# A change to a kernel

A Trainium2 kernel in raw Bass. Each change is traced through the code before it is run; then its result is given, and at the end why.

## The inputs

From the reference program:

~~~python
kernel_name = 'mk_perceiver_d1_seqx_r2_e82a37'
~~~

The reference program's inputs, by name, type and shape:

~~~text
x: float32 [2, 128, 512]
ctx_1024: float32 [2, 2048, 512]
L0_xattn_Wq: float32 [512, 512]
L0_xattn_bq: float32 [512]
L0_xattn_Wkv: float32 [512, 1024]
L0_xattn_bkv: float32 [1024]
L0_xattn_Wo: float32 [512, 512]
L0_xattn_bo: float32 [512]
L0_attn_Wq: float32 [512, 512]
L0_attn_Wk: float32 [512, 512]
L0_attn_Wv: float32 [512, 512]
L0_attn_Wo: float32 [512, 512]
L0_attn_bo: float32 [512]
L0_ffn_weight: float32 [512, 512]
L0_ffn_bias: float32 [512]
~~~

## The kernel

This version passes the check below. Parts that the changes do not touch are left out, as marked.

~~~python
import numpy as np
import concourse.bass as bass
from concourse import mybir
from contextlib import ExitStack
F32 = mybir.dt.float32
F32R = mybir.dt.float32r
I32 = mybir.dt.int32
ALU = mybir.AluOpType
ACT = mybir.ActivationFunctionType
AX = mybir.AxisListType
P = 128
B, TQ, E = 2, 128, 512
TK = 2048
H, D = 16, 32
C = E // P
HG = P // D
UK = 512
UT = UK // P
PAIRS = TK // UK
UNITS = B * PAIRS
SLOTS = UT * C
QSCALE = float(D) ** -0.5
LN_EPS = 1e-5
LH = 4
GG = C - 1
HALF = 64
GW = GG * P
NEG = -3.0e38
QB = 32
FP6_MAX = 7.5
ROUND = 1.5 * 2.0 ** 20
PIECES = {0: ("K", 0), 1: None, 2: ("V", 0), 3: None,
          4: ("T", 0), 5: ("K", 1), 6: ("V", 1), 7: None, 8: ("T", 1), 9: ("K", 2),
          10: ("V", 2), 11: ("T", 2), 12: ("K", 3), 13: ("V", 3), 14: ("T", 3), 15: None}
PER_UNIT = 12
HI_PER_UNIT = 12
PRO_PIECES = 16
PRO_HI = 16
def pieces_of(first_slot, last_slot, transposes, done):
    number, split = done
    out = {}
    for s in range(first_slot, last_slot):
        piece = PIECES[s]
        if piece is None or (piece[0] == "T" and not transposes):
            continue
        out[s] = (piece[0], piece[1], number, split)
        number += 1
        split += {"T": 1, "K": 2, "V": 0}[piece[0]]
    return out
HEAD = pieces_of(0, C, True, (0, 0))
REST = pieces_of(C, SLOTS, True, (2, 2))
REST_NO_T = pieces_of(C, SLOTS, False, (2, 2))
T_END = REST[14][2] + 1
LAST_PIECES = 2 + len(REST_NO_T)
QUANT_STEPS = 2
QUANT_SLOTS = {(UNITS - 2 + n // SLOTS, n % SLOTS): QUANT_STEPS * (n - C) for n in range(C, C + 26)}
WEIGHT_T_SLOTS = {1: 0, 2: 1, 9: 2, 15: 3}
WEIGHT_T_OUT_SLOTS = {3: 0, 4: 1, 10: 2, 15: 3}
OUT_SLOT, ADD_SLOT, NORM_SLOT, NORM_T_OUT_SLOT = 4, 9, 11, 13
CROSS_SLOTS, NORM_T_SLOT, LOCAL_SLOT, GLOBAL_SLOT = (6, 8), 12, 14, 15
def at(u, per_unit, base):
    return base if u is None else u * (2 * per_unit) + base
def q_part(q, rows, j):
    cols = slice((j % 2) * TQ, (j % 2 + 1) * TQ)
    return q[rows, :, :, j // 2, cols].rearrange("p b m q -> p (b m) q")
def q_pair(q, rows, pair):
    return q[rows, :, :, pair].rearrange("p b m n -> p (b m) n")
def flat3(a):
    return a.rearrange("p a b -> p (a b)")
def flat5(t):
    return t[:].rearrange("p a b c d -> p (a b c d)").bitcast(F32)
TAIL_SIGNALS = (
# ... lines 73 to 97 left out
    "dots",
    "dots_masked",
    "dots_exp",
    "dots_soft",
    "dots_T",
    "dots_T_out",
    "loc_done",
    "loc_out",
    "self_proj",
    "w_quant",
    "w_T",
    "w_T_out",
    "quantised",
    "quant_T",
    "quant_T_out",
    "ffn_done",
    "final",
    "stored",
)
def perceiver_block(nc, x, ctx_in, xWq, xbq, xWkv, xbkv, xWo, xbo, aWq, aWk, aWv, aWo, abo, fW, fb, out):
    cx = ExitStack()
    with cx:
        def sb(name, shape, dt=F32):
            return cx.enter_context(nc.sbuf_tensor(name, shape, dt))
        def pb(name):
            return cx.enter_context(nc.psum_tensor(name, [P, 512], F32))
        def sem(name):
            return cx.enter_context(nc.semaphore(name))
        raw = sb("raw", [P, UT, E])
        kT = sb("kT", [P, 2, C, 2, UK], F32R)
        v = sb("v", [P, 2, UT, E])
        vn = sb("vn", [P, 2, E])
        ex = sb("ex", [P, 2, H, TQ])
        wkv_hi = sb("wkv_hi", [P, C, 2 * E], F32R)
        wkv_lo = sb("wkv_lo", [P, C, 2 * E], F32R)
        q_hi = sb("q_hi", [P, B, C, 2, 2 * TQ], F32R)
        q_lo = sb("q_lo", [P, B, C, 2, 2 * TQ], F32R)
        xt = sb("xt", [P, B, E])
        xn = sb("xn", [P, B, E])
        wo = sb("wo", [P, C, E])
        outT = sb("outT", [P, B, C, TQ])
        bias_rows = sb("bias_rows", [P, 4, E])
        ident = sb("ident", [P, P])
        causal = sb("causal", [P, P])
# ... lines 142 to 144 left out
        rsums = sb("rsums", [P, 2, H])
        bk_col = sb("bk_col", [P, C])
        bq_col = sb("bq_col", [P, C])
        stats = sb("stats", [P, B, 6])
        mv = sb("mv", [P, B, 2])
        var_eps = sb("var_eps", [P, B])
        rstd = sb("rstd", [P, B])
        minus_half = sb("minus_half", [P, B])
        small = sb("small", [P, 8, 32])
        quant_y = sb("quant_y", [P, E])
        with ExitStack() as until_projected:
            ctxT_hi, ctxT_lo = (
                until_projected.enter_context(nc.sbuf_tensor(name, [P, 2, C, UK], F32R)) for name in ("ctxT_hi", "ctxT_lo"))
        def flat(t):
            return t.rearrange("p a b c -> p (a b c)") if len(t.shape) == 4 else t.rearrange("p a b -> p (a b)")
        wkv_raw = flat(ex[:]).rearrange("p (c n) -> p c n", c=C)
        wq = v[:, 1]
        xnT = flat(vn[:]).rearrange("p (c b q) -> p c b q", c=C, b=B)
        qs = outT
        ctxT_hi_place, ctxT_lo_place = (sb(name, [P, 2, C, E]) for name in ("ctxT_hi_place", "ctxT_lo_place"))
        aWq_sb, aWk_sb, aWv_sb, aWo_sb = ctxT_hi_place[:, 0], ctxT_lo_place[:, 0], ctxT_hi_place[:, 1], ctxT_lo_place[:, 1]
        wdT = v[:, 0]
        normT = outT
        raw_f, wo_f, xn_f, v_f, vn_f = flat(raw[:]), flat(wo[:]), flat(xn[:]), flat(v[:, 1]), flat(vn[:])
        ex_f = ex[:].rearrange("p t h q -> p (t h q)")
        gq, gq_e, gk_e, gk = (v_f[:, n * GW:(n + 1) * GW] for n in range(4))
        gqT = v_f[:, 4 * GW:5 * GW].rearrange("p (m n) -> p m n", m=GG)
        dots_sb = ex_f[:, 0:1024].rearrange("p (b j k) -> p b j k", j=LH, b=B)
        dotsT = ex_f[:, 1024:2048].rearrange("p (b j k) -> p b j k", j=LH, b=B)
        attnT = ex_f[:, 2048:3072].rearrange("p (m b q) -> p m b q", m=C, b=B)
        kvm = ex_f[:, 3072:3072 + B * GW].rearrange("p (b m n) -> p b m n", b=B, m=GG)
        gv = vn_f[:, 0:GG * (P + 1)].rearrange("p (m n) -> p m n", m=GG)
        lq, lk, lv = (xn[:, :, n * P:(n + 1) * P] for n in range(3))
        score = [pb(f"score{m}") for m in range(C)]
        proj = [pb(f"proj{n}") for n in range(2)]
# ... lines 180 to 197 left out
        fw_loaded = sem("fw_loaded")
        aw_loaded = {n: sem(f"aw{n}_loaded") for n in "qkvo"}
# ... lines 200 to 214 left out
        piece = sem("piece")
        hi = sem("hi")
        drained = sem("drained")
        scored = sem("scored")
        maxed = sem("maxed")
        exped = sem("exped")
        summed = sem("summed")
        scaled = sem("scaled")
        mixed = sem("mixed")
        dve_step = sem("dve_step")
        done = {n: sem(n) for n in TAIL_SIGNALS}
        ctx_rows = ctx_in.rearrange("b (i p t) e -> i b p t e", p=P, t=UT)
        def weight(w):
            return w.rearrange("(c p) n -> p c n", p=P)
        block = cx.enter_context(nc.Block())
        @block.sync
        def _(sp):
            sp.dma_start(raw[:], ctx_rows[0, 0]).then_inc(ctx_loaded, 16)
            sp.dma_start(xt[:], x.rearrange("b p e -> p b e")).then_inc(x_loaded, 16)
            sp.dma_start(wq, weight(xWq)).then_inc(wq_loaded, 16)
            for n, row in enumerate((xbkv[E:2 * E], xbo, abo, fb)):
                sp.dma_start(bias_rows[:, n], row.partition_broadcast(P)).then_inc(rows_loaded, 16)
            sp.wait_ge(piece, C)
            sp.dma_start(raw[:], ctx_rows[0, 1]).then_inc(ctx_loaded, 16)
            sp.dma_start(wo[:], weight(xWo)).then_inc(wo_loaded, 16)
            sp.wait_ge(piece, 3 * C)
            sp.dma_start(raw[:], ctx_rows[1, 0]).then_inc(ctx_loaded, 16)
            sp.wait_ge(piece, PRO_PIECES + T_END)
            sp.dma_start(raw[:], ctx_rows[1, 1]).then_inc(ctx_loaded, 16)
            with sp.Fori(2, PAIRS) as i:
                for b in range(B):
                    sp.wait_ge(piece, i * (2 * PER_UNIT) + (PRO_PIECES + PER_UNIT * (b - 3) + T_END))
                    sp.dma_start(raw[:], ctx_rows[bass.ds(i, 1), b].rearrange("o p t e -> (o p) t e")
                                 ).then_inc(ctx_loaded, 16)
            sp.wait_ge(piece, PRO_PIECES + PER_UNIT * (UNITS - 3) + T_END)
            sp.dma_start(raw[:], weight(fW)).then_inc(fw_loaded, 16)
            sp.wait_ge(piece, PRO_PIECES + PER_UNIT * (UNITS - 2))
            sp.dma_start(aWq_sb, weight(aWq)).then_inc(aw_loaded["q"], 16)
            sp.dma_start(aWk_sb, weight(aWk)).then_inc(aw_loaded["k"], 16)
            sp.wait_ge(piece, PRO_PIECES + PER_UNIT * (UNITS - 2) + LAST_PIECES)
            sp.dma_start(aWv_sb, weight(aWv)).then_inc(aw_loaded["v"], 16)
            sp.dma_start(aWo_sb, weight(aWo)).then_inc(aw_loaded["o"], 16)
            for b in range(B):
                sp.wait_ge(done["final"], b + 1)
                sp.dma_start(out[b], xt[:, b]).then_inc(done["stored"], 16)
            sp.wait_ge(done["stored"], 16 * B)
        @block.gpsimd
        def _(pool):
            nc.gpsimd.memset(ident[:], 0.0).then_inc(consts, 1)
            nc.gpsimd.memset(minus_half[:], -0.5).then_inc(consts, 1)
            nc.gpsimd.memset(causal[:], 0.0).then_inc(consts, 1)
            nc.gpsimd.memset(blocks[:], 1.0).then_inc(consts, 1)
            pool.wait_ge(consts, 4)
            nc.gpsimd.affine_select(out=ident[:], in_=ident[:], compare_op=ALU.not_equal, fill=1.0, base=0,
                                    pattern=[[-1, P]], channel_multiplier=1).then_inc(consts, 1)
            nc.gpsimd.memset(flat5(q_hi), 0.0).then_inc(q_zero, 1)
            pool.wait_ge(var_first, B)
            nc.gpsimd.tensor_tensor(rstd[:], var_eps[:], minus_half[:], ALU.pow).then_inc(rstd_first, 1)
            nc.gpsimd.memset(flat5(q_lo), 0.0).then_inc(q_zero, 1)
            nc.gpsimd.affine_select(out=causal[:], in_=causal[:], compare_op=ALU.is_ge, fill=NEG, base=0,
                                    pattern=[[-1, P]], channel_multiplier=1).then_inc(consts, 1)
            nc.gpsimd.affine_select(out=blocks[:], in_=blocks[:], compare_op=ALU.is_ge, fill=0.0, base=0,
                                    pattern=[[-D, HG], [0, D]], channel_multiplier=1).then_inc(consts, 1)
            pool.wait_ge(consts, 7)
            nc.gpsimd.affine_select(out=blocks[:], in_=blocks[:], compare_op=ALU.is_ge, fill=0.0, base=D - 1,
                                    pattern=[[D, HG], [0, D]], channel_multiplier=-1).then_inc(consts, 1)
            def add_bias(n, b):
                nc.gpsimd.tensor_tensor(xt[:, b], xt[:, b], bias_rows[:, n], ALU.add).then_inc(done["bias_added"], 1)
            def power(b, n):
                pool.wait_ge(done["var_ready"], n)
                nc.gpsimd.tensor_tensor(rstd[:, b:b + 1], var_eps[:, b:b + 1], minus_half[:, b:b + 1], ALU.pow
                                        ).then_inc(done["rstd_tail"], 1)
            def scale(b, t, count):
                pool.wait_ge(summed, count)
                nc.gpsimd.tensor_tensor(
                    vn[:, t % 2].rearrange("p (h d) -> p h d", h=H), v[:, b, t].rearrange("p (h d) -> p h d", h=H),
                    rsums[:, t % 2].unsqueeze(2).to_broadcast([P, H, D]), ALU.mult).then_inc(scaled, 1)
            pool.wait_ge(xn_ready, B)
            pool.wait_ge(rows_loaded, 16 * 4)
            for b in range(B):
                add_bias(1, b)
            with pool.Fori(0, PAIRS - 1) as i:
                for b in range(B):
                    for t in range(UT):
                        scale(b, t, i * (2 * UT) + (UT * b + t + 1))
            for t in range(UT):
                scale(0, t, UT * (UNITS - 2) + t + 1)
            for t in range(2):
                scale(1, t, UT * (UNITS - 1) + t + 1)
            power(0, 1)
            scale(1, 2, UT * (UNITS - 1) + 3)
            pool.wait_ge(done["norm_ready"], 1)
            add_bias(2, 0)
            scale(1, 3, UT * UNITS)
            pool.wait_ge(mixed, B + UT * UNITS)
            nc.gpsimd.memset(gv[:, :, P:P + 1], 1.0).then_inc(done["attn_zero"], 1)
            nc.gpsimd.memset(attnT[:, 1:, :, 0:HALF], 0.0).then_inc(done["attn_zero"], 1)
            power(1, 2)
            pool.wait_ge(done["norm_ready"], 2)
            add_bias(2, 1)
            for b in range(B):
                power(b, B + b + 1)
                pool.wait_ge(done["norm_ready"], B + b + 1)
                add_bias(3, b)
        @block.scalar
        def _(act):
            act.dma_start(wkv_raw[:, :, 0:E], weight(xWkv)[:, :, 0:E]).then_inc(wkv_loaded[0], 16)
            act.dma_start(bq_col[:], xbq.rearrange("(m p) -> p m", p=P), allow_slow_non_contiguous=True
                          ).then_inc(cols_loaded, 16)
            act.dma_start(bk_col[:], xbkv[0:E].rearrange("(m p) -> p m", p=P), allow_slow_non_contiguous=True
                          ).then_inc(cols_loaded, 16)
            act.dma_start(wkv_raw[:, :, E:], weight(xWkv)[:, :, E:]).then_inc(wkv_loaded[1], 16)
            def split_weight(n):
                act.wait_ge(wkv_loaded[n // C], 16)
                cols = slice(n * P, (n + 1) * P)
                nc.scalar.activation(wkv_hi[:, :, cols], wkv_raw[:, :, cols], ACT.Copy).then_inc(w_hi, 1)
            def split_T(c, par, bank, count):
                act.wait_ge(piece, count)
                nc.scalar.activation(ctxT_hi[:, par, c], bank[:], ACT.Copy).then_inc(hi, 1)
            def split_K(m, par, bank, count):
                act.wait_ge(piece, count)
                for pair in range(2):
                    rows = slice(pair * 2 * D, (pair + 1) * 2 * D)
                    nc.scalar.activation(kT[rows, par, m, pair], bank[rows], ACT.Identity,
                                         bias=bk_col[rows, m:m + 1]).then_inc(hi, 1)
# ... lines 340 to 351 left out
            for n in range(C, 2 * C):
                split_weight(n)
            act.wait_ge(bq_ready, 1)
            for m in range(C):
                act.wait_ge(q_done, 2 * (m // 2) + 2)
                nc.scalar.activation(qs[:, :, m], score[2 + m // 2][:, (m % 2) * 256:(m % 2) * 256 + 256]
                                     .rearrange("p (b q) -> p b q", b=B), ACT.Identity,
                                     bias=bq_col[:, m:m + 1], scale=QSCALE).then_inc(q_out, 1)
            for c in range(C):
                split_T(c, 1, proj[c % 2], 2 * C + c + 1)
            act.wait_ge(q_out, C)
            act.wait_ge(q_zero, 2)
            for j in range(HG):
                rows = slice(D * j, D * j + D)
                nc.scalar.activation(q_part(q_hi, rows, j), qs[rows].rearrange("p b m q -> p (b m) q"), ACT.Copy
                                     ).then_inc(q_split, 1)
            act.wait_ge(q_split, HG)
            nc.scalar.activation(q_pair(q_hi, slice(2 * D, P), 0), q_pair(q_hi, slice(0, 2 * D), 0).bitcast(F32),
                                 ACT.Copy).then_inc(q_copied, 1)
            def attention(u, uc, b, slots, pieces):
                for s in slots:
                    t, m = divmod(s, C)
                    act.wait_ge(maxed, at(u, SLOTS, SLOTS * uc + s + 1))
                    if m == 0 and not (u is None and uc == 0 and t == 0):
                        act.wait_ge(mixed, at(u, UT, B + UT * uc + t - 1))
                    for j in range(HG):
                        h = HG * m + j
                        ins = nc.scalar.activation(ex[:, t % 2, h], score[m][:, j * TQ:(j + 1) * TQ], ACT.Exp,
                                                   bias=negmax[:, m, j:j + 1], accum_out=sums[:, t % 2, h:h + 1])
                    ins.then_inc(exped, 1)
                    if s in pieces and pieces[s][0] != "V":
                        kind, c, number, _ = pieces[s]
                        split = split_K if kind == "K" else split_T
                        split(c, 1 - b if kind == "K" else b, proj[number % 2],
                              at(u, PER_UNIT, PRO_PIECES + PER_UNIT * uc + number + 1))
                    if u is None and uc == UNITS - 1:
                        if s in WEIGHT_T_OUT_SLOTS:
                            r = WEIGHT_T_OUT_SLOTS[s]
                            act.wait_ge(done["w_T"], r + 1)
                            if r == 0:
                                act.wait_ge(scaled, UT * (UNITS - 1))
                            nc.scalar.activation(wdT[:, :, r * P:(r + 1) * P],
                                                 proj[r % 2][:].rearrange("p (c o) -> p c o", c=C),
                                                 ACT.Copy).then_inc(done["w_T_out"], 1)
            def local_out(b):
                act.wait_ge(done["local_done"], b + 1)
                nc.scalar.activation(lq[:, b], local_bank[b][:, 0:P], ACT.Copy, scale=QSCALE
                                     ).then_inc(done["local_out"], 1)
                nc.scalar.activation(xn[:, b, P:3 * P], local_bank[b][:, P:3 * P], ACT.Copy
                                     ).then_inc(done["local_out"], 1)
            attention(None, 0, 0, range(0, C), HEAD)
            with act.Fori(0, PAIRS - 1) as i:
# ... lines 404 to 409 left out
            def local_exp(b):
                act.wait_ge(done["dots_masked"], b + 1)
                for j in range(LH):
                    g = LH * b + j
                    ins = nc.scalar.activation(dots_sb[:, b, j], dots_sb[:, b, j], ACT.Exp,
                                               bias=small[:, 4, g:g + 1], accum_out=small[:, 5, g:g + 1])
                ins.then_inc(done["dots_exp"], 1)
            def dots_T_out(b):
                act.wait_ge(done["dots_T"], b + 1)
                nc.scalar.activation(dotsT[:, b].rearrange("p j k -> p (j k)"), dotsT_bank[b][:], ACT.Copy
                                     ).then_inc(done["dots_T_out"], 1)
            local_out(0)
            local_exp(0)
            local_out(1)
            act.wait_ge(done["gq_shifted"], 1)
            nc.scalar.activation(gq_e, gq, ACT.Exp).then_inc(done["gq_exp"], 1)
            local_exp(1)
            act.wait_ge(done["gk_min"], 1)
            nc.scalar.activation(gk_e, gk_e, ACT.Exp).then_inc(done["gk_exp"], 1)
            dots_T_out(0)
# ... lines 430 to 444 left out
        def _(pe):
            def transposed(c, par, bank, raw_wait):
                if c == 0:
                    pe.wait_ge(ctx_loaded, raw_wait)
                for t in range(UT):
                    ins = nc.tensor.transpose(bank[:, t * P:(t + 1) * P], raw[:, t, c * P:(c + 1) * P], ident[:])
                ins.then_inc(piece, 1)
            def keys(m, par, bank, last_chunk=None):
                for c in range(C):
                    if last_chunk is not None and c == C - 1:
                        pe.wait_ge(drained, last_chunk)
                    w = slice(m * P, (m + 1) * P)
                    nc.tensor.matmul(proj[bank][:], wkv_hi[:, c, w], ctxT_hi[:, par, c], start=c == 0, stop=False)
                    nc.tensor.matmul(proj[bank][:], wkv_hi[:, c, w], ctxT_lo[:, par, c], start=False, stop=False)
                    ins = nc.tensor.matmul(proj[bank][:], wkv_lo[:, c, w], ctxT_hi[:, par, c],
                                           start=False, stop=c == C - 1)
                ins.then_inc(piece, 1)
            def values(t, par, bank):
                for c in range(C):
                    k = slice(t * P, (t + 1) * P)
                    nc.tensor.matmul(proj[bank][:], ctxT_hi[:, par, c, k], wkv_hi[:, c, E:], start=c == 0, stop=False)
                    nc.tensor.matmul(proj[bank][:], ctxT_hi[:, par, c, k], wkv_lo[:, c, E:], start=False, stop=False)
                    ins = nc.tensor.matmul(proj[bank][:], ctxT_lo[:, par, c, k], wkv_hi[:, c, E:],
                                           start=False, stop=c == C - 1)
                ins.then_inc(piece, 1)
# ... lines 470 to 473 left out
            def first_keys(m):
                pe.wait_ge(w_ready, m + 1)
                pe.wait_ge(drained, C + m - 1)
                keys(m, 0, m % 2)
# ... lines 478 to 503 left out
            def mix(b, t, count):
                pe.wait_ge(scaled, count)
                for m in range(C):
                    for j in range(HG):
                        h = HG * m + j
                        ins = nc.tensor.matmul(att[b][D * j:D * j + D, m * TQ:(m + 1) * TQ],
                                               vn[:, t % 2, h * D:(h + 1) * D], ex[:, t % 2, h],
                                               start=False, stop=True, skip_group_check=True)
                ins.then_inc(mixed, 1)
            def attention(u, uc, b, slots, pieces):
                for s in slots:
                    t, m = divmod(s, C)
                    if s >= C or not (u is None and uc == 0):
                        pe.wait_ge(exped, at(u, SLOTS, SLOTS * uc + s - C + 1))
                    k = slice(t * P, (t + 1) * P)
                    for pair in range(2):
# ... lines 520 to 524 left out
                    if s in pieces:
                        kind, c, number, _ = pieces[s]
                        pe.wait_ge(drained, at(u, PER_UNIT, PRO_PIECES + PER_UNIT * uc + number - 1))
                        if kind == "K":
                            keys(c, 1 - b, number % 2,
# ... lines 530 to 532 left out
                        else:
                            transposed(c, b, proj[number % 2], at(u, 16, 16 * (uc + 3)))
                    if u is None and uc == UNITS - 1:
                        beside_last_unit(s)
                    if m == C - 1 and not (u is None and uc == 0 and t == 0):
                        before = (t - 1) % UT
                        mix(b if t else 1 - b, before, at(u, UT, UT * uc + t))
            def beside_last_unit(s):
                if s in WEIGHT_T_SLOTS:
                    r = WEIGHT_T_SLOTS[s]
                    pe.wait_ge(done["w_quant"], r + 1)
                    pe.wait_ge(drained, PRO_PIECES + PER_UNIT * (UNITS - 2) + LAST_PIECES)
                    if r >= 2:
                        pe.wait_ge(done["w_T_out"], r - 1)
                    for c in range(C):
                        ins = nc.tensor.transpose(proj[r % 2][:, c * P:(c + 1) * P],
                                                  raw[:, r, c * P:(c + 1) * P], ident[:])
                    ins.then_inc(done["w_T"], 1)
                if s in CROSS_SLOTS:
                    half = CROSS_SLOTS.index(s)
                    cross(0, range(half * C // 2, (half + 1) * C // 2))
                if s == NORM_T_SLOT:
                    transpose_rows(0)
                if s == LOCAL_SLOT:
                    for n in "qkv":
                        pe.wait_ge(aw_loaded[n], 16)
                    pe.wait_ge(done["w_T_out"], 3)
                    local(0)
                if s == GLOBAL_SLOT:
                    global_part(0, gq_bank, 1, aWq_sb, "gq_done")
            def cross(b, groups):
                pe.wait_ge(wo_loaded, 16)
                pe.wait_ge(done["out_rows"], b + 1)
                for m in groups:
                    ins = nc.tensor.matmul(cross_bank[b][:], outT[:, b, m], wo[:, m], start=m == 0, stop=m == C - 1)
                if m == C - 1:
                    ins.then_inc(done["cross_proj"], 1)
            def transpose_rows(b):
                pe.wait_ge(done["norm_ready"], b + 1)
                for c in range(C):
                    ins = nc.tensor.transpose(normT_bank[b][:, c * P:(c + 1) * P], xn[:, b, c * P:(c + 1) * P], ident[:])
                ins.then_inc(done["norm_T"], 1)
            def local(b):
                pe.wait_ge(done["norm_T_out"], b + 1)
                for n, w in enumerate((aWq_sb, aWk_sb, aWv_sb)):
                    for c in range(C):
                        tokens, dims = normT[:, b, c], w[:, c, 0:P]
                        lhsT, rhs = (tokens, dims) if n == 2 else (dims, tokens)
                        ins = nc.tensor.matmul(local_bank[b][:, n * P:(n + 1) * P], lhsT, rhs,
                                               start=c == 0, stop=c == C - 1)
                ins.then_inc(done["local_done"], 1)
            def global_part(b, bank, half, w, signal):
                for c in range(C):
                    ins = nc.tensor.matmul(bank[b * HALF:(b + 1) * HALF, 0:GW],
                                           normT[:, b, c, half * HALF:(half + 1) * HALF], w[:, c, P:],
                                           start=c == 0, stop=c == C - 1)
                ins.then_inc(done[signal], 1)
# ... lines 590 to 598 left out
            def dots(b):
                pe.wait_ge(done["local_out"], 2 * b + 2)
                for j in range(LH):
                    ins = nc.tensor.matmul(dots_bank[j][:, b * TQ:(b + 1) * TQ], lq[D * j:D * j + D, b],
                                           lk[D * j:D * j + D, b], start=True, stop=True)
                ins.then_inc(done["dots"], 1)
            def transpose_dots(b):
                pe.wait_ge(done["dots_soft"], b + 1)
                pe.wait_ge(done["dots_masked"], B)
                for j in range(LH):
                    ins = nc.tensor.transpose(dotsT_bank[b][:, j * P:(j + 1) * P], dots_sb[:, b, j], ident[:])
                ins.then_inc(done["dots_T"], 1)
# ... lines 611 to 650 left out
            pe.wait_ge(done["attn_zero"], 2)
            pe.wait_ge(aw_loaded["o"], 16)
            for b in range(B):
                for m in (1, 2, 3, 0):
# ... lines 655 to 668 left out
        def _(dve):
            steps = [0]
            def link(ins):
                steps[0] += 1
                ins.then_inc(dve_step, 1)
                dve.wait_ge(dve_step, steps[0])
            def variance(b):
                link(nc.vector.bn_stats(stats[:, b], xt[:, b]))
                link(nc.vector.bn_aggr(mv[:, b], stats[:, b]))
                return nc.vector.tensor_scalar(var_eps[:, b:b + 1], mv[:, b, 1:2], LN_EPS, None, ALU.add)
            def normalise(b):
                return nc.vector.tensor_scalar(xn[:, b], xt[:, b], mv[:, b, 0:1], rstd[:, b:b + 1],
                                               ALU.subtract, ALU.mult)
            def residual(b, bank, bias_count):
                dve.wait_ge(done["bias_added"], bias_count)
                link(nc.vector.tensor_tensor(xt[:, b], bank[:], xt[:, b], ALU.add))
                variance(b).then_inc(done["var_ready"], 1)
            def quantise(step, src, y, p2, t, amax, rscale, scale, last=None):
                nb = src.shape[1] // QB
                def by_block(a):
                    return a.rearrange("p (n k) -> p n k", k=QB)
                def wide(s):
                    return s.unsqueeze(2).to_broadcast([P, nb, QB])
                V = nc.vector
                ins = {
                    0: lambda: V.tensor_reduce(amax, by_block(src), AX.X, ALU.max, apply_absolute_value=True),
                    1: lambda: V.tensor_scalar(scale, amax, 1.0 / FP6_MAX, 1e-30, ALU.mult, ALU.max),
                    2: lambda: V.reciprocal(rscale, scale),
                    3: lambda: V.tensor_tensor(by_block(y), by_block(src), wide(rscale), ALU.mult),
                    4: lambda: V.tensor_scalar(p2.bitcast(I32), y.bitcast(I32), 0x7F800000, None, ALU.bitwise_and),
                    5: lambda: V.tensor_scalar(p2, p2, 1.0, None, ALU.max),
                    6: lambda: V.scalar_tensor_tensor(t, p2, ROUND, y, ALU.mult, ALU.add),
                    7: lambda: V.scalar_tensor_tensor(t, p2, ROUND, t, ALU.mult, ALU.subtract),
                    8: lambda: V.scalar_tensor_tensor(y, t, -1.0, y, ALU.mult, ALU.subtract),
                    9: lambda: V.scalar_tensor_tensor(y, y, 16.0, p2, ALU.mult, ALU.is_ge),
                    10: lambda: V.tensor_tensor(y, y, p2, ALU.mult),
                    11: lambda: V.scalar_tensor_tensor(t, y, 0.125, t, ALU.mult, ALU.add),
                    12: lambda: V.scalar_tensor_tensor(by_block(src), by_block(t), -1.0, wide(scale),
                                                       ALU.mult, ALU.mult),
                }[step]()
                if step == 12 and last is not None:
                    ins.then_inc(last, 1)
                else:
                    link(ins)
            for b in range(B):
                nc.vector.memset(att[b][:], 0.0).then_inc(mixed, 1)
            def low_weight(n):
                cols = slice(n * P, (n + 1) * P)
                dve.wait_ge(w_hi, n + 1)
                nc.vector.tensor_tensor(wkv_lo[:, :, cols], wkv_raw[:, :, cols], wkv_hi[:, :, cols].bitcast(F32),
                                        ALU.subtract).then_inc(w_ready, 1)
            def drain_T(c, par, bank, hi_count):
                dve.wait_ge(hi, hi_count)
                nc.vector.tensor_tensor(ctxT_lo[:, par, c], bank[:], ctxT_hi[:, par, c].bitcast(F32),
                                        ALU.subtract).then_inc(drained, 1)
            def drain_K(m, par, bank, hi_count):
                for pair in range(2):
                    dve.wait_ge(hi, hi_count + pair)
                    rows = slice(pair * 2 * D, (pair + 1) * 2 * D)
                    others = slice((1 - pair) * 2 * D, (2 - pair) * 2 * D)
                    ins = nc.vector.scalar_tensor_tensor(
                        kT[others, par, m, pair], bank[rows], bk_col[rows, m:m + 1],
                        kT[rows, par, m, pair].bitcast(F32), ALU.add, ALU.subtract)
                ins.then_inc(drained, 1)
            def drain_V(t, par, bank, count):
                dve.wait_ge(piece, count)
                nc.vector.tensor_tensor(v[:, par, t], bank[:], bias_rows[:, 0], ALU.add).then_inc(drained, 1)
            for c in range(C):
                drain_T(c, 0, first_T[c], c + 1)
# ... lines 738 to 756 left out
            for j in range(HG):
                rows = slice(D * j, D * j + D)
                dve.wait_ge(q_split, j + 1)
                nc.vector.tensor_tensor(q_part(q_lo, rows, j), qs[rows].rearrange("p b m q -> p (b m) q"),
                                        q_part(q_hi, rows, j).bitcast(F32), ALU.subtract).then_inc(q_ready, 1)
                if j:
                    drain_V(j - 1, 0, proj[(j - 1) % 2], 3 * C + j)
# ... lines 764 to 766 left out
            def attention(u, uc, b, slots, pieces):
                for s in slots:
                    t, m = divmod(s, C)
                    dve.wait_ge(scored, at(u, SLOTS, SLOTS * uc + s + 1))
                    nc.vector.tensor_reduce(negmax[:, m], score[m][:].rearrange("p (j q) -> p j q", j=HG), AX.X,
                                            ALU.max, negate=True).then_inc(maxed, 1)
                    if m == 1 and not (u is None and uc == 0 and t == 0):
                        dve.wait_ge(exped, at(u, SLOTS, SLOTS * uc + s - 1))
                        nc.vector.reciprocal(rsums[:, (t - 1) % 2], sums[:, (t - 1) % 2]).then_inc(summed, 1)
                    if s - 1 in slots and s - 1 in pieces:
                        kind, c, number, split = pieces[s - 1]
                        if kind == "V":
                            drain_V(c, 1 - b, proj[number % 2], at(u, PER_UNIT, PRO_PIECES + PER_UNIT * uc + number + 1))
                        else:
                            drain = drain_K if kind == "K" else drain_T
                            drain(c, 1 - b if kind == "K" else b, proj[number % 2],
                                  at(u, HI_PER_UNIT, PRO_HI + HI_PER_UNIT * uc + split + 1))
                    if u is None and (uc, s) in QUANT_SLOTS:
                        first = QUANT_SLOTS[uc, s]
                        for k in range(first, first + QUANT_STEPS):
                            r, step = divmod(k, 13)
                            if r < C:
                                if k == 0:
                                    dve.wait_ge(fw_loaded, 16)
                                quantise(step, raw[:, r], quant_y[:], xn[:, 1], flat3(outT[:, 1]), small[:, 0, 0:16],
                                         small[:, 1, 0:16], small[:, 2, 0:16], done["w_quant"])
                    if u is None and uc == UNITS - 1:
                        beside_last_unit(s)
            def rows_out(b):
                dve.wait_ge(mixed, B + UT * (UNITS - 1 + b))
                nc.vector.tensor_copy(flat3(outT[:, b]), att[b][:]).then_inc(done["out_rows"], 1)
            def norm_T_out(b):
                dve.wait_ge(done["norm_T"], b + 1)
                nc.vector.tensor_copy(flat3(normT[:, b]), normT_bank[b][:]).then_inc(done["norm_T_out"], 1)
            def beside_last_unit(s):
                if s == OUT_SLOT:
                    rows_out(0)
                if s == ADD_SLOT:
                    dve.wait_ge(done["cross_proj"], 1)
                    residual(0, cross_bank[0], B)
                if s == NORM_SLOT:
                    dve.wait_ge(done["rstd_tail"], 1)
                    normalise(0).then_inc(done["norm_ready"], 1)
                if s == NORM_T_OUT_SLOT:
                    norm_T_out(0)
# ... lines 812 to 818 left out
            attention(None, UNITS - 1, 1, range(0, SLOTS), {})
            dve.wait_ge(exped, SLOTS * UNITS)
            nc.vector.reciprocal(rsums[:, 1], sums[:, 1]).then_inc(summed, 1)
            def mask_dots(b):
                dve.wait_ge(done["dots"], b + 1)
                for j in range(LH):
                    ins = nc.vector.tensor_tensor(dots_sb[:, b, j], dots_bank[j][:, b * TQ:(b + 1) * TQ], causal[:],
                                                  ALU.add)
                link(ins)
                nc.vector.tensor_reduce(small[:, 4, LH * b:LH * b + LH], dots_sb[:, b], AX.X, ALU.max, negate=True
                                        ).then_inc(done["dots_masked"], 1)
            def soften_dots(b):
                dve.wait_ge(done["dots_exp"], b + 1)
                g = slice(LH * b, LH * b + LH)
                link(nc.vector.reciprocal(small[:, 7, g], small[:, 5, g]))
                nc.vector.tensor_tensor(dots_sb[:, b], dots_sb[:, b], small[:, 7, g].unsqueeze(2).to_broadcast([P, LH, TQ]),
                                        ALU.mult).then_inc(done["dots_soft"], 1)
# ... lines 836 to 845 left out
            def by_head(a):
                return a.rearrange("p (h d) -> p h d", d=D)
            def over_dims(a):
                return a.unsqueeze(2).to_broadcast([P, GW // D, D])
# ... lines 850 to 856 left out
            link(nc.vector.reciprocal(grec, gsum))
            nc.vector.tensor_tensor(by_head(gq_e), by_head(gq_e), over_dims(grec), ALU.mult).then_inc(done["gq_soft"], 1)
            dve.wait_ge(done["gk_done"], B)
            nc.vector.tensor_scalar(gk_e, gk_bank[:, 0:GW], 0.0, None, ALU.min).then_inc(done["gk_min"], 1)
# ... lines 861 to 864 left out
            for b in range(B):
# ... lines 866 to 872 left out
                nc.vector.tensor_tensor(kvm[:, b], kvm[:, b], blocks[:].unsqueeze(1).to_broadcast([P, GG, P]),
                                        ALU.mult).then_inc(done["kv_ready"], 1)
            dve.wait_ge(done["glob_done"], 1)
            nc.vector.tensor_copy(attnT[:, 1:, :, HALF:], glob_bank[:, 0:GW].rearrange("p (m b n) -> p m b n", m=GG, b=B)
                                  ).then_inc(done["glob_out"], 1)
            for b in range(B):
                dve.wait_ge(done["self_proj"], b + 1)
                residual(b, self_bank[b], B + B)
                dve.wait_ge(done["rstd_tail"], B + b + 1)
                normalise(b).then_inc(done["norm_ready"], 1)
                dve.wait_ge(done["norm_ready"], B + b + 1)
                cols = slice(b * E, (b + 1) * E)
                for step in range(13):
                    quantise(step, xn[:, b], wo_f[:, cols], wo_f[:, B * E:][:, cols], raw_f[:, cols],
                             *(small[:, n, 16 * b:16 * b + 16] for n in range(3)), done["quantised"])
            for b in range(B):
                dve.wait_ge(done["ffn_done"], b + 1)
                dve.wait_ge(done["bias_added"], 3 * B)
                nc.vector.tensor_tensor(xt[:, b], ffn_bank[b][:], xt[:, b], ALU.add).then_inc(done["final"], 1)
_INS = ["x", "ctx_1024", "L0_xattn_Wq", "L0_xattn_bq", "L0_xattn_Wkv", "L0_xattn_bkv", "L0_xattn_Wo", "L0_xattn_bo",
        "L0_attn_Wq", "L0_attn_Wk", "L0_attn_Wv", "L0_attn_Wo", "L0_attn_bo", "L0_ffn_weight", "L0_ffn_bias"]
def kernel(**inputs):
    import numpy as _np
# ... lines 896 to 900 left out
    for name in _INS:
        a = _np.ascontiguousarray(inputs[name])
        arrays[f"in_{name}"] = a
        args.append(nc.dram_tensor(f"in_{name}", a.shape, _mybir.dt.from_np(a.dtype), kind="ExternalInput").ap())
    args.append(nc.dram_tensor("result", (2, 128, 512), _mybir.dt.float32, kind="ExternalOutput").ap())
# ... lines 906 to 908 left out
~~~

## The check

Each version is built for the chip and then run in the instruction-level simulator with its race detector on. The run must end, and the outputs must be finite and agree with the reference within bounds. A version can fail by a data race, a semaphore race, a deadlock, NaN or inf, wrong values, a read of memory that it has not written, or a refusal by the build. The simulator fills memory that was never written with NaN and refuses most reads of bytes that still belong to an earlier tile.

## Change 1, to the kernel above

~~~diff
--- before.py
+++ after.py
@@ -52,10 +52,16 @@
 REST_NO_T = pieces_of(C, SLOTS, False, (2, 2))
 T_END = REST[14][2] + 1
 LAST_PIECES = 2 + len(REST_NO_T)
-QUANT_STEPS = 2
-QUANT_SLOTS = {(UNITS - 2 + n // SLOTS, n % SLOTS): QUANT_STEPS * (n - C) for n in range(C, C + 26)}
-WEIGHT_T_SLOTS = {1: 0, 2: 1, 9: 2, 15: 3}
-WEIGHT_T_OUT_SLOTS = {3: 0, 4: 1, 10: 2, 15: 3}
+VECTOR_STEPS, ALL_STEPS = 6, 13
+QUANT_ROWS, POOL_QUANT_ROWS = (0, 1), (2, 3)
+QUANT_STEPS = ([(2, k) for k in range(VECTOR_STEPS)] + [(0, k) for k in range(ALL_STEPS)]
+               + [(3, k) for k in range(VECTOR_STEPS)] + [(1, k) for k in range(ALL_STEPS)])
+POOL_STEPS = 10
+QUANT_SLOTS = ([(UNITS - 2, s) for s in range(C, SLOTS) for _ in range(2)] + [(UNITS - 1, s) for s in range(3) for _ in range(2)]
+               + [(UNITS - 1, s) for s in range(3, 12)])
+POOL_QUANT_STEPS = 3
+WEIGHT_T_SLOTS = {1: (0, 0), 2: (1, 2), 9: (2, 1), 15: (3, 3)}
+WEIGHT_T_OUT_SLOTS = {3: (0, 0), 4: (1, 2), 10: (2, 1), 15: (3, 3)}
 OUT_SLOT, ADD_SLOT, NORM_SLOT, NORM_T_OUT_SLOT = 4, 9, 11, 13
 CROSS_SLOTS, NORM_T_SLOT, LOCAL_SLOT, GLOBAL_SLOT = (6, 8), 12, 14, 15
 def at(u, per_unit, base):
@@ -104,7 +110,9 @@
     "loc_done",
     "loc_out",
     "self_proj",
+    "w_half_quant",
     "w_quant",
+    "w_quant_pool",
     "w_T",
     "w_T_out",
     "quantised",
@@ -128,8 +136,6 @@
         v = sb("v", [P, 2, UT, E])
         vn = sb("vn", [P, 2, E])
         ex = sb("ex", [P, 2, H, TQ])
-        wkv_hi = sb("wkv_hi", [P, C, 2 * E], F32R)
-        wkv_lo = sb("wkv_lo", [P, C, 2 * E], F32R)
         q_hi = sb("q_hi", [P, B, C, 2, 2 * TQ], F32R)
         q_lo = sb("q_lo", [P, B, C, 2, 2 * TQ], F32R)
         xt = sb("xt", [P, B, E])
@@ -151,21 +157,26 @@
         rstd = sb("rstd", [P, B])
         minus_half = sb("minus_half", [P, B])
         small = sb("small", [P, 8, 32])
-        quant_y = sb("quant_y", [P, E])
         with ExitStack() as until_projected:
-            ctxT_hi, ctxT_lo = (
-                until_projected.enter_context(nc.sbuf_tensor(name, [P, 2, C, UK], F32R)) for name in ("ctxT_hi", "ctxT_lo"))
+            def early(name, shape):
+                return until_projected.enter_context(nc.sbuf_tensor(name, shape, F32R))
+            ctxT_hi = early("ctxT_hi", [P, 2, C, UK])
+            ctxT_lo = early("ctxT_lo", [P, 2, C, UK])
+            wkv_hi = early("wkv_hi", [P, C, 2 * E])
+            wkv_lo = early("wkv_lo", [P, C, 2 * E])
+        over_ctxT_hi = sb("over_ctxT_hi", [P, 2 * C, E])
+        over_ctxT_lo = sb("over_ctxT_lo", [P, 2 * C, E])
+        over_wkv = sb("over_wkv", [P, 4, C, E])
         def flat(t):
             return t.rearrange("p a b c -> p (a b c)") if len(t.shape) == 4 else t.rearrange("p a b -> p (a b)")
         wkv_raw = flat(ex[:]).rearrange("p (c n) -> p c n", c=C)
         wq = v[:, 1]
         xnT = flat(vn[:]).rearrange("p (c b q) -> p c b q", c=C, b=B)
         qs = outT
-        ctxT_hi_place, ctxT_lo_place = (sb(name, [P, 2, C, E]) for name in ("ctxT_hi_place", "ctxT_lo_place"))
-        aWq_sb, aWk_sb, aWv_sb, aWo_sb = ctxT_hi_place[:, 0], ctxT_lo_place[:, 0], ctxT_hi_place[:, 1], ctxT_lo_place[:, 1]
+        aWq_sb, aWk_sb, aWv_sb, aWo_sb = (over_wkv[:, n] for n in range(4))
         wdT = v[:, 0]
         normT = outT
-        raw_f, wo_f, xn_f, v_f, vn_f = flat(raw[:]), flat(wo[:]), flat(xn[:]), flat(v[:, 1]), flat(vn[:])
+        wo_f, xn_f, v_f, vn_f = flat(wo[:]), flat(xn[:]), flat(v[:, 1]), flat(vn[:])
         ex_f = ex[:].rearrange("p t h q -> p (t h q)")
         gq, gq_e, gk_e, gk = (v_f[:, n * GW:(n + 1) * GW] for n in range(4))
         gqT = v_f[:, 4 * GW:5 * GW].rearrange("p (m n) -> p m n", m=GG)
@@ -222,10 +233,18 @@
         scaled = sem("scaled")
         mixed = sem("mixed")
         dve_step = sem("dve_step")
+        pool_step = sem("pool_step")
         done = {n: sem(n) for n in TAIL_SIGNALS}
         ctx_rows = ctx_in.rearrange("b (i p t) e -> i b p t e", p=P, t=UT)
         def weight(w):
             return w.rearrange("(c p) n -> p c n", p=P)
+        def w_scales(r):
+            return (small[:, 2 * k + r // 2, 16 * (r % 2):16 * (r % 2) + 16] for k in range(3))
+        def w_temps(r):
+            own = {2: (over_ctxT_hi[:, 0], over_ctxT_hi[:, 1]), 3: (over_ctxT_hi[:, 2], over_ctxT_hi[:, 3])}
+            if r in own:
+                return *own[r], over_ctxT_lo[:, 3]
+            return over_ctxT_lo[:, 0], over_ctxT_lo[:, 1], over_ctxT_lo[:, 2]
         block = cx.enter_context(nc.Block())
         @block.sync
         def _(sp):
@@ -248,12 +267,9 @@
                                  ).then_inc(ctx_loaded, 16)
             sp.wait_ge(piece, PRO_PIECES + PER_UNIT * (UNITS - 3) + T_END)
             sp.dma_start(raw[:], weight(fW)).then_inc(fw_loaded, 16)
-            sp.wait_ge(piece, PRO_PIECES + PER_UNIT * (UNITS - 2))
-            sp.dma_start(aWq_sb, weight(aWq)).then_inc(aw_loaded["q"], 16)
-            sp.dma_start(aWk_sb, weight(aWk)).then_inc(aw_loaded["k"], 16)
             sp.wait_ge(piece, PRO_PIECES + PER_UNIT * (UNITS - 2) + LAST_PIECES)
-            sp.dma_start(aWv_sb, weight(aWv)).then_inc(aw_loaded["v"], 16)
-            sp.dma_start(aWo_sb, weight(aWo)).then_inc(aw_loaded["o"], 16)
+            for n, w, place in zip("qkvo", (aWq, aWk, aWv, aWo), (aWq_sb, aWk_sb, aWv_sb, aWo_sb)):
+                sp.dma_start(place, weight(w)).then_inc(aw_loaded[n], 16)
             for b in range(B):
                 sp.wait_ge(done["final"], b + 1)
                 sp.dma_start(out[b], xt[:, b]).then_inc(done["stored"], 16)
@@ -297,12 +313,47 @@
                 for b in range(B):
                     for t in range(UT):
                         scale(b, t, i * (2 * UT) + (UT * b + t + 1))
+            pool_steps = [0]
+            def pool_link(ins):
+                pool_steps[0] += 1
+                ins.then_inc(pool_step, 1)
+                pool.wait_ge(pool_step, pool_steps[0])
+            def finish_quantising(step, out, y, p2, t, scale):
+                G = nc.gpsimd
+                def by_block(a):
+                    return a.rearrange("p (n k) -> p n k", k=QB)
+                ins = [
+                    lambda: G.tensor_scalar(out, p2, ROUND, None, ALU.mult),
+                    lambda: G.tensor_tensor(t, out, y, ALU.add),
+                    lambda: G.tensor_tensor(t, t, out, ALU.subtract),
+                    lambda: G.tensor_tensor(y, t, y, ALU.subtract),
+                    lambda: G.tensor_scalar(y, y, 16.0, None, ALU.mult),
+                    lambda: G.tensor_tensor(y, y, p2, ALU.subtract),
+                    lambda: G.tensor_scalar(y, y, 0.0, 0.125, ALU.is_ge, ALU.mult),
+                    lambda: G.tensor_tensor(y, y, p2, ALU.mult),
+                    lambda: G.tensor_tensor(t, t, y, ALU.subtract),
+                    lambda: G.tensor_tensor(by_block(out), by_block(t), scale.unsqueeze(2).to_broadcast([P, E // QB, QB]),
+                                            ALU.mult),
+                ][step]()
+                if step == POOL_STEPS - 1:
+                    ins.then_inc(done["w_quant_pool"], 1)
+                else:
+                    pool_link(ins)
+            def quantise_next(n):
+                for r, step in [(r, k) for r in POOL_QUANT_ROWS for k in range(POOL_STEPS)][n * POOL_QUANT_STEPS:(n + 1) * POOL_QUANT_STEPS]:
+                    if step == 0:
+                        pool.wait_ge(done["w_half_quant"], POOL_QUANT_ROWS.index(r) + 1)
+                    finish_quantising(step, raw[:, r], *w_temps(r), list(w_scales(r))[2])
             for t in range(UT):
                 scale(0, t, UT * (UNITS - 2) + t + 1)
+                quantise_next(t)
             for t in range(2):
                 scale(1, t, UT * (UNITS - 1) + t + 1)
-            power(0, 1)
+                if t == 1:
+                    power(0, 1)
+                quantise_next(UT + t)
             scale(1, 2, UT * (UNITS - 1) + 3)
+            quantise_next(UT + 2)
             pool.wait_ge(done["norm_ready"], 1)
             add_bias(2, 0)
             scale(1, 3, UT * UNITS)
@@ -386,12 +437,12 @@
                               at(u, PER_UNIT, PRO_PIECES + PER_UNIT * uc + number + 1))
                     if u is None and uc == UNITS - 1:
                         if s in WEIGHT_T_OUT_SLOTS:
-                            r = WEIGHT_T_OUT_SLOTS[s]
-                            act.wait_ge(done["w_T"], r + 1)
-                            if r == 0:
+                            n, r = WEIGHT_T_OUT_SLOTS[s]
+                            act.wait_ge(done["w_T"], n + 1)
+                            if n == 0:
                                 act.wait_ge(scaled, UT * (UNITS - 1))
                             nc.scalar.activation(wdT[:, :, r * P:(r + 1) * P],
-                                                 proj[r % 2][:].rearrange("p (c o) -> p c o", c=C),
+                                                 proj[n % 2][:].rearrange("p (c o) -> p c o", c=C),
                                                  ACT.Copy).then_inc(done["w_T_out"], 1)
             def local_out(b):
                 act.wait_ge(done["local_done"], b + 1)
@@ -539,13 +590,16 @@
                         mix(b if t else 1 - b, before, at(u, UT, UT * uc + t))
             def beside_last_unit(s):
                 if s in WEIGHT_T_SLOTS:
-                    r = WEIGHT_T_SLOTS[s]
-                    pe.wait_ge(done["w_quant"], r + 1)
+                    n, r = WEIGHT_T_SLOTS[s]
+                    if r in QUANT_ROWS:
+                        pe.wait_ge(done["w_quant"], QUANT_ROWS.index(r) + 1)
+                    else:
+                        pe.wait_ge(done["w_quant_pool"], POOL_QUANT_ROWS.index(r) + 1)
                     pe.wait_ge(drained, PRO_PIECES + PER_UNIT * (UNITS - 2) + LAST_PIECES)
-                    if r >= 2:
-                        pe.wait_ge(done["w_T_out"], r - 1)
+                    if n >= 2:
+                        pe.wait_ge(done["w_T_out"], n - 1)
                     for c in range(C):
-                        ins = nc.tensor.transpose(proj[r % 2][:, c * P:(c + 1) * P],
+                        ins = nc.tensor.transpose(proj[n % 2][:, c * P:(c + 1) * P],
                                                   raw[:, r, c * P:(c + 1) * P], ident[:])
                     ins.then_inc(done["w_T"], 1)
                 if s in CROSS_SLOTS:
@@ -683,13 +737,13 @@
                 dve.wait_ge(done["bias_added"], bias_count)
                 link(nc.vector.tensor_tensor(xt[:, b], bank[:], xt[:, b], ALU.add))
                 variance(b).then_inc(done["var_ready"], 1)
-            def quantise(step, src, y, p2, t, amax, rscale, scale, last=None):
+            def quantise(step, src, y, p2, t, amax, rscale, scale, last, half=None):
                 nb = src.shape[1] // QB
+                V = nc.vector
                 def by_block(a):
                     return a.rearrange("p (n k) -> p n k", k=QB)
                 def wide(s):
                     return s.unsqueeze(2).to_broadcast([P, nb, QB])
-                V = nc.vector
                 ins = {
                     0: lambda: V.tensor_reduce(amax, by_block(src), AX.X, ALU.max, apply_absolute_value=True),
                     1: lambda: V.tensor_scalar(scale, amax, 1.0 / FP6_MAX, 1e-30, ALU.mult, ALU.max),
@@ -706,8 +760,10 @@
                     12: lambda: V.scalar_tensor_tensor(by_block(src), by_block(t), -1.0, wide(scale),
                                                        ALU.mult, ALU.mult),
                 }[step]()
-                if step == 12 and last is not None:
+                if step == ALL_STEPS - 1:
                     ins.then_inc(last, 1)
+                elif step == VECTOR_STEPS - 1 and half is not None:
+                    ins.then_inc(half, 1)
                 else:
                     link(ins)
             for b in range(B):
@@ -781,15 +837,13 @@
                             drain = drain_K if kind == "K" else drain_T
                             drain(c, 1 - b if kind == "K" else b, proj[number % 2],
                                   at(u, HI_PER_UNIT, PRO_HI + HI_PER_UNIT * uc + split + 1))
-                    if u is None and (uc, s) in QUANT_SLOTS:
-                        first = QUANT_SLOTS[uc, s]
-                        for k in range(first, first + QUANT_STEPS):
-                            r, step = divmod(k, 13)
-                            if r < C:
-                                if k == 0:
-                                    dve.wait_ge(fw_loaded, 16)
-                                quantise(step, raw[:, r], quant_y[:], xn[:, 1], flat3(outT[:, 1]), small[:, 0, 0:16],
-                                         small[:, 1, 0:16], small[:, 2, 0:16], done["w_quant"])
+                    for (r, step), slot in zip(QUANT_STEPS, QUANT_SLOTS):
+                        if u is None and (uc, s) == slot:
+                            if (r, step) == QUANT_STEPS[0]:
+                                dve.wait_ge(fw_loaded, 16)
+                                dve.wait_ge(piece, PRO_PIECES + PER_UNIT * (UNITS - 2))
+                            quantise(step, raw[:, r], *w_temps(r), *w_scales(r), done["w_quant"],
+                                     done["w_half_quant"] if r in POOL_QUANT_ROWS else None)
                     if u is None and uc == UNITS - 1:
                         beside_last_unit(s)
             def rows_out(b):
@@ -883,7 +937,7 @@
                 dve.wait_ge(done["norm_ready"], B + b + 1)
                 cols = slice(b * E, (b + 1) * E)
                 for step in range(13):
-                    quantise(step, xn[:, b], wo_f[:, cols], wo_f[:, B * E:][:, cols], raw_f[:, cols],
+                    quantise(step, xn[:, b], wo_f[:, cols], wo_f[:, B * E:][:, cols], vn_f[:, cols],
                              *(small[:, n, 16 * b:16 * b + 16] for n in range(3)), done["quantised"])
             for b in range(B):
                 dve.wait_ge(done["ffn_done"], b + 1)
~~~

### Trace

1. The diff, hunk by hunk.
   - Constants: the quantisation schedule becomes two lists that are zipped, `QUANT_STEPS` and `QUANT_SLOTS`. `WEIGHT_T_SLOTS` and `WEIGHT_T_OUT_SLOTS` now hold (order n, row r).
   - Signals: `w_half_quant`, `w_quant_pool` and `pool_step` are new.
   - Buffers: `wkv_hi` and `wkv_lo` join `until_projected`. `over_ctxT_hi`, `over_ctxT_lo` and `over_wkv` follow it. `quant_y`, the two places and `raw_f` go.
   - `w_scales` and `w_temps` hand out slices of `small` and of the over buffers.
   - SP: four weight loads into `over_wkv`, all after the last piece.
   - Pool: ten finishing steps for rows 2 and 3 of `raw`, three per `quantise_next`.
   - ACT: the copies out use bank `proj[n % 2]` and columns of row r.
   - PE: each weight transpose waits on `w_quant` or `w_quant_pool`.
   - DVE: `quantise` gains a half signal, its slot loop zips the two lists, and the final quantise uses `vn_f` as t.

2. Space and overlay. `ctxT_hi` and `ctxT_lo` are 2·4·512·4 = 16 KiB each per partition, and `wkv_hi` and `wkv_lo` are 4·1024·4 = 16 KiB each. `over_ctxT_hi` and `over_ctxT_lo` are 8·512·4 = 16 KiB each, and `over_wkv` is 4·4·512·4 = 32 KiB. The 64 KiB are the same bytes in the same order, and `quant_y` gives 2 KiB back. No space fault.

3. Are the temporaries free when DVE first writes them? `w_temps` uses indices 0 to 3 of each over buffer, which are the parity 0 half of `ctxT`. Unit 6 has b = 0, and its K and V pieces read parity 1. Parity 0 is read last by the pieces of unit 5, which end at 16 + 12·6 = 88. DVE does `dve.wait_ge(piece, PRO_PIECES + PER_UNIT * (UNITS - 2))`, that is 88, before its first step. The earlier ACT writes reached DVE through `hi`. Closed. Within a row, step 3 writes y and step 4 writes p2 before either is read.

4. Are the attention weights loaded too soon over `wkv`? SP waits piece ≥ 88 + `LAST_PIECES`. HEAD holds 2 pieces (slots 0 and 2) and REST_NO_T holds 6, so 96. The last keys and values of unit 6 are then done, and no later piece reads `wkv_hi`. `local(0)` waits `aw_loaded` for q, k and v at slot 14. Closed.

5. Pool legality and arithmetic. Every operand is SBUF, and the Trainium skill bars GpSimd from PSUM. With q the rounded value: t = q, y = q − y, then (16y − p2 ≥ 0)·0.125·p2 is taken from q, and the result is scaled. DVE keeps −q, adds 0.125·p2 where its test holds, and multiplies by −1 and the scale: the same value. Within a row, neighbouring Pool steps are linked by `pool_step`. Seven calls of three cover the 20 steps. `small` rows 0 to 5 give every row of `raw` its own 16 columns per quantity. Closed.

6. Which DVE slot runs each step? `QUANT_STEPS` indices: row 2 has 0–5, row 0 has 6–18, row 3 has 19–24, row 1 has 25–37, 38 in all. `QUANT_SLOTS` indices: 0–23 are unit 6, slots 4 to 15, two each. 24–29 are unit 7, slots 0 to 2, two each. 30–38 are unit 7, slots 3 to 11, one each.
   - Index 5 (row 2, half): unit 6, slot 6, so `w_half_quant` = 1.
   - Index 18 (row 0, step 12): unit 6, slot 13, so `w_quant` = 1.
   - Index 24 (row 3, half): unit 7, slot 0, so `w_half_quant` = 2.
   - Index 37 (row 1, step 12): 30 is slot 3, so 37 is unit 7, slot 10. `w_quant` = 2 there, and index 38 stays unused.

7. Do the first two weight transposes get their signals? At PE slot 1 row 0 needs `w_quant` ≥ 1, met in unit 6. At PE slot 2 row 2 needs `w_quant_pool` ≥ 1. Pool finishes row 2 at the first step of `quantise_next(3)`, after `scale(0, 3, 28)`, whose `summed` comes from DVE at unit 7, slot 1. That slot needs the scores of slot 1 and the exponentials of unit 6, both ahead of the PE wait. Closed.

8. Does PE slot 9 get its signal? `WEIGHT_T_SLOTS` has `9: (2, 1)`, so n = 2 and r = 1. Row 1 is in `QUANT_ROWS`, and PE does `pe.wait_ge(done["w_quant"], QUANT_ROWS.index(r) + 1)`, that is ≥ 2. By step 6 the second increment is issued in DVE slot 10 of unit 7. Before it, that slot does `dve.wait_ge(scored, at(u, SLOTS, SLOTS * uc + s + 1))`: 16·7 + 10 + 1 = 123. Who raises `scored` to 123?

9. PE `attention` runs `for s in slots`: it waits `exped` for slot s − C, does the pair loop for slot s, then pieces, then `beside_last_unit(s)`. The score matmuls and their increment are among the left-out lines 520–524, inside the body of slot s. The printed waits, `exped` at s − C + 1 on PE and `scored` at s + 1 on DVE, fit one increment per slot. The scores of slot 10 thus come after the call for slot 9 on PE's stream. PE stands at slot 9 with `w_quant` at 1, `scored` stays at 122, and DVE waits for 123 before index 37. Neither can move.

10. Could another increment of `w_quant` break the cycle? In `quantise` it is given only at `step == ALL_STEPS - 1`. Rows 2 and 3 stop at step 5 and raise `w_half_quant` instead, while Pool raises `w_quant_pool`. Only rows 0 and 1 count. After DVE slot 9 the last step issued is index 36, step 11 of row 1. The old schedule finished the row needed at slot 9 at step 38, slot 7 of unit 7, so it had room. The cycle stands on every schedule.

11. Remaining places. PE slot 15 needs `w_quant_pool` ≥ 2, which Pool gives in `quantise_next(6)` after `summed` 31, from DVE slot 13; that would be in time. For the final quantise, `vn_f` has 1024 columns and b = 1 takes 512 to 1023. Its overlap with `gv` comes after `glob_done` and `self_proj`. No fault there.

12. Weighing. The overlay and the Pool arithmetic close, and no race, bad operand or unwritten read is seen before unit 7. The certain fault is the circular wait at slots 9 and 10 of the last unit: PE waits for `w_quant` 2, and DVE waits for `scored` 123. The forecast is a deadlock.

Verdict before the run: it deadlocks (chance of passing: 4 in 100).

### Result

The version deadlocked.

~~~text
DeadlockException: Deadlock detected!
simulate(): machine quiescent with 41 timeline(s) still parked — deadlock:
  core 0 I-2084: parked on SemWait { wait: SyncWait { sync_type: semaphore, id: 176, ant_name: Some("w_quant"), wait_mode: sem_ge_imm, wait_value: Some(2), wait_reg: None }, receive_overhead_ns: 12 }
  core 0 I-220: parked on SemWait { wait: SyncWait { sync_type: semaphore, id: 134, ant_name: Some("summed"), wait_mode: sem_ge_imm, wait_value: Some(31), wait_reg: None }, receive_overhead_ns: 35 }
  core 0 I-2862: parked on SemWait { wait: SyncWait { sync_type: semaphore, id: 131, ant_name: Some("scored"), wait_mode: sem_ge_imm, wait_value: Some(123), wait_reg: None }, receive_overhead_ns: 7 }
[cut]
~~~

## Trying a fix

Step 9 found it. The parked I-2084 is PE's slot 9 wait for w_quant 2, and I-2862 is DVE's slot 10 wait for scored 123. Pool's summed 31 is downstream, due in DVE slot 13. Index 37 must move to slot 9 or earlier.

~~~diff
--- before.py
+++ after.py
@@ -58,6 +58,6 @@
                + [(3, k) for k in range(VECTOR_STEPS)] + [(1, k) for k in range(ALL_STEPS)])
 POOL_STEPS = 10
-QUANT_SLOTS = ([(UNITS - 2, s) for s in range(C, SLOTS) for _ in range(2)] + [(UNITS - 1, s) for s in range(3) for _ in range(2)]
-               + [(UNITS - 1, s) for s in range(3, 12)])
+QUANT_SLOTS = ([(UNITS - 2, s) for s in range(C, SLOTS) for _ in range(2)] + [(UNITS - 1, s) for s in range(6) for _ in range(2)]
+               + [(UNITS - 1, s) for s in range(6, 8)])
 POOL_QUANT_STEPS = 3
 WEIGHT_T_SLOTS = {1: (0, 0), 2: (1, 2), 9: (2, 1), 15: (3, 3)}
~~~

Indices 24 to 35 fill slots 0 to 5, 36 is slot 6 and 37 is slot 7: 38 entries for 38 steps. DVE then gives w_quant 2 after scored 120, ahead of PE's wait in slot 9. Indices 5, 18 and 24 keep their slots, so the Pool waits stay met. The main risk is a race in the overlay or Pool arithmetic that the deadlock hid. Chance of passing: 85 in 100.

The patched version passed the check.

The pass confirms that the new slots cure the circular wait; no chip ran the patched version. It adds no wait and gives up only the spread of row 1's last eight steps, one to a slot over slots 3 to 10; they now fill slots 3 to 7. "Index 37 must move" is too strong: by the printed waits, PE's entry `9: (2, 1)` could move to slot 10 instead, untried. That one increment of `scored` falls in each slot rests on left-out lines.

## Why change 1 failed

The rule that decides the case: a step that one engine awaits in a slot has to be finished by the other engine in a slot that it can reach, and whose waits can be met, without anything that the first engine issues after its own wait for that step. It follows from each engine's program order and from PE issuing a slot's scores before it calls `beside_last_unit(s)`. Before the change the row wanted at slot 9 was done two slots earlier.

The waits are the kernel's own semaphores, and the Trainium skill's page on debugging hangs names an unsatisfiable set of semaphore waits as a cause of hangs, so a chip would hang too (not run).

The trace in hindsight. The forecast of a deadlock was right, by the true cause; steps 6, 8 and 9 decided it. Recounted, 24 + 6 + 9 = 39 places for 38 steps, and the piece counts 88 and 96 hold.

Step 9 rested partly on the left-out lines that raise `scored`; the two parked waits, side by side, bear its reading out. Step 11's account of slot 13 fits the remaining parked instruction shown. The patched version touches only the schedule and passes, so the check found nothing in the overlay and the Pool arithmetic of steps 2 to 5.

To carry over. When work is respread over slots that two engines walk together, expand the schedule to the index of the last step and check that no wait up to and in its slot needs, directly or through another engine, something that the consumer issues only after its wait for that step.
